# A change to a kernel

A Trainium2 kernel in raw Bass. Each change is traced through the code before it is run; then its result is given, and at the end why.

## The inputs

From the reference program:

~~~python
kernel_name = 'mk_gnn_resnorm_d2_gnn_r16_25a2c8'
~~~

The reference program's inputs, by name, type and shape:

~~~text
x: float32 [3125, 256]
src: int32 [103125]
dst: int32 [103125]
L0_gnn_Wq: float32 [256, 256]
L0_gnn_bq: float32 [256]
L0_gnn_Wk: float32 [256, 256]
L0_gnn_bk: float32 [256]
L0_gnn_Wv: float32 [256, 256]
L0_gnn_bv: float32 [256]
L0_gnn_Wp: float32 [256, 256]
L0_gnn_bp: float32 [256]
L0_gnn_ln_g: float32 [256]
L0_gnn_ln_b: float32 [256]
L0_gnn_W1: float32 [1024, 256]
L0_gnn_b1: float32 [1024]
L0_gnn_W2: float32 [256, 1024]
L0_gnn_b2: float32 [256]
L1_gnn_W_s: float32 [256, 256]
L1_gnn_W_t: float32 [256, 256]
L1_gnn_W_attn: float32 [1, 256]
L1_gnn_W_fc: float32 [256, 256]
L1_gnn_b_fc: float32 [256]
~~~

## The kernel

This version passes the check below. Parts that the changes do not touch are left out, as marked.

~~~python
from contextlib import ExitStack
import numpy as np
import concourse.bass as bass
from concourse import mybir
ALU = mybir.AluOpType
ACT = mybir.ActivationFunctionType
AX = mybir.AxisListType.X
F32 = mybir.dt.float32
BF16 = mybir.dt.bfloat16
I32 = mybir.dt.int32
I16 = mybir.dt.int16
P = 128
N_NODES = 3125
C = 256
H = 8
HD = C // H
FF = 4 * C
KC = C // P
NF = FF // P
E_DRAWN = 50000
N_EDGES = 2 * E_DRAWN + N_NODES
W = -(-N_NODES // P)
NP = W * P
FAKE = NP - 1
T = -(-N_EDGES // P)
TB = -(-T // P)
TPAD = TB * P
WN = N_NODES // W
G = 30
S = 10
THIRDS = G // S
PAIRS = G // 2
SLOTS = S // 2
FLIGHT = 5
AHEAD = 9
RING = 3
R = 2 * RING
HALVES = G // R
BLOCKS = -(-T // G)
PARTS = 3
PIECE = G // PARTS
SPAN = 2 * R
LOOKED = THIRDS * SPAN
# ... lines 44 to 54 stand in the diff
FAR_NODE = 100000.0
SPREAD = 60.0
assert W % NB == 0 and TPAD >= T + 2 * G and G == THIRDS * S and WN * W == N_NODES and VISITS > W * BLOCKS + 2
def build(nc, io):
    ctx = ExitStack()
    with ctx:
        def sb(name, shape, dt=F32):
            return ctx.enter_context(nc.sbuf_tensor("sb_" + name, shape, dt))
        def psum(name, shape, dt=F32):
            return ctx.enter_context(nc.psum_tensor("ps_" + name, shape, dt))
        def sem(name):
            return ctx.enter_context(nc.semaphore(name))
        def dram(name, shape, dt=F32):
# ... lines 68 to 79 stand in the diff
        iota_w = sb("iota_w", [P, P])
# ... lines 81 to 83 left out
        n_tab = sb("n_tab", [P, VISITS])
# ... lines 85 to 89 left out
        wqkv = sb("wqkv", [P, KC, 3 * C])
        wp = sb("wp", [P, KC, C])
        w1 = sb("w1", [P, KC, FF])
        w2 = sb("w2", [P, NF, C])
# ... lines 94 to 99 left out
        bfc = sb("bfc", [P, C])
# ... lines 101 to 108 stand in the diff
        src_hib = sb("src_hib", [P, TPAD], BF16)
        src_lob = sb("src_lob", [P, TPAD], BF16)
        e_all = sb("e_all", [P, TPAD])
        ring = sb("ring", [P, W, C])
# ... lines 113 to 120 stand in the diff
        dst_rows = early[:, 0:TPAD].bitcast(I32).rearrange("p (b e) -> p b e", b=TB)
# ... lines 122 to 129 left out
        past = early[0:W, visit_at:visit_at + VISITS]
# ... lines 131 to 136 left out
        wf = sb("wf", [1, 5, W])
# ... lines 138 to 144 stand in the diff
        drow = bits[:, 0:HALVES].bitcast(I16)
        away = bits[:, HALVES]
        lo_t = bits[:, 0:THIRDS]
        hi_g = bits[:, THIRDS:5].rearrange("p b j e -> p (b j e)")[:, 0:THIRDS * R * 3 * W].rearrange("p (c n) -> p c n", c=THIRDS)
        dst_g = sb("dst_g", [P, G])
        ex_g = sb("ex_g", [P, LOOKED])
        onehot = sb("onehot", [P, R, P])
# ... lines 152 to 161 stand in the diff
        xw, xm = xwm[:, 0], xwm[:, 1]
        xwm_flat = xwm[:].rearrange("p b s c -> p (b s c)")
        xs = msg[:].rearrange("p j c -> p (j c)")[:, 0:NB * C].rearrange("p (s c) -> p s c", s=NB)
        h0 = xm
        hn = sb("hn", [P, NB, C])
# ... lines 167 to 182 left out
        x1_rows = tr[:, 1].rearrange("p k n -> p (k n)")
        lo_row = msg[:].rearrange("p j c -> p (j c)")[:, 0:THIRDS * R * P // 2].bitcast(BF16).rearrange("p (c n) -> p c n", c=THIRDS)
        def slots_in(region, n):
            return region[:, 0:R * n].rearrange("p (j c) -> p j c", j=R)
# ... lines 187 to 195 stand in the diff
        hots_t = [xwm_flat[:, 0:G * P // 2].bitcast(BF16).rearrange("p (j n) -> p j n", j=G),
                  parts_f[:, kv_at:kv_at + G * P // 2].bitcast(BF16).rearrange("p (j n) -> p j n", j=G)]
# ... lines 198 to 204 stand in the diff
        denom = sb("denom", [P, 3, W])
# ... lines 206 to 210 left out
        px = psum("px", [P, 6, 512])
# ... lines 212 to 220 left out
        tables = sem("tables")
# ... lines 222 to 225 left out
        node_in = [sem(f"node_in{L}") for L in range(2)]
# ... lines 227 to 229 left out
        x1_row_in = sem("x1_row_in")
# ... lines 231 to 239 left out
        split_v = sem("split_v")
# ... lines 241 to 244 left out
        pool_seen = sem("pool_seen")
        slots_free = [sem(f"slots_free{L}") for L in range(3)]
# ... lines 247 to 252 left out
        expd = [sem(f"expd{L}") for L in range(2)]
# ... lines 254 to 264 left out
        na = sem("na")
        nt = sem("nt")
        npl = sem("npl")
# ... lines 268 to 273 stand in the diff
        t_ready = sem("t_ready")
        zs = sem("zs")
# ... lines 276 to 284 left out
        dpe = sem("dpe")
        fv = sem("fv")
        dsplit = sem("dsplit")
        sp_seen, act_seen = sem("sp_seen"), sem("act_seen")
        dve_seen = sem("dve_seen")
# ... lines 290 to 292 left out
        x_out = [sem(f"x_out{c}") for c in range(THIRDS)]
        x_in = [sem(f"x_in{c}") for c in range(THIRDS)]
        x1_back = [sem(f"x1_back{i}") for i in range(NB)]
# ... lines 296 to 298 left out
        lo_in = sem("lo_in")
# ... lines 300 to 328 left out
        FIELDS = {"tile": (0, T - 1), "node": (1, N_NODES - WN), "parity": (2, 1)}
# ... lines 330 to 342 left out
        def last_visit(eng):
            return eng.value_load(vtot[0:1, 1:2], min_val=W - 1, max_val=VISITS - 2)
        def visit_before(eng):
            return eng.value_load(vtot[0:1, 2:3], min_val=W - 2, max_val=VISITS - 3)
        def flight(p):
            return 2 * (p % RING), 2 * (p % RING) + 1
        def places(p):
            return slice(2 * (p % RING), 2 * (p % RING) + 2)
        def landed(eng, L, total, v, p):
            eng.wait_ge(gathered[p], (v + total) * 32 + 32 if L else v * 32 + 32)
        def pair(p):
            return slice(2 * (p % FLIGHT), 2 * (p % FLIGHT) + 2)
# ... lines 355 to 362 left out
        def proj_slots(p):
            return (proj_kept if streamed(p) else proj_narrow)[chunk(p)][:, in_half(p), :]
# ... lines 365 to 367 left out
        GATHERED = [[p for p in range(PAIRS) if not streamed(p) and chunk(p) == c] for c in range(THIRDS)]
        EARLY = (PAIRS + 1) // 2
        def flat(ap):
            return ap.rearrange("p o c -> p (o c)")
        def steps(names):
            return {n: i + 1 for i, n in enumerate(names)}
        def batch_steps(names):
            out, n = {}, 0
            for name in names:
                if name.endswith("*"):
                    for i in range(NB):
                        n += 1
                        out[name[:-1], i] = n
                else:
                    n += 1
# ... lines 383 to 389 stand in the diff
        DGS = steps(["shift", "dst", "gathered", "streamed"])
# ... lines 391 to 395 left out
        GTS = steps(["aggT", "y"])
# ... lines 397 to 403 stand in the diff
        late = px[:, 5, 0:C]
        tbank = [pa, pn]
        spare = parts[:].rearrange("p w a c -> p (w a c)").bitcast(F32)
# ... lines 407 to 413 stand in the diff
        block_ends = spare[0:NBLK, small_at:small_at + 2]
        block_diag = spare[0:NBLK, small_at + 2:small_at + 2 + 2 * NBLK].rearrange("p (a k) -> p a k", a=2)
# ... lines 416 to 426 left out
        hi_ex = spare_b[:, hi_at + 2 * G * W:hi_at + 5 * G * W].rearrange("p (a n j) -> p a n j", a=3, j=G)
        ex_parts = spare_b[:, hi_at + 5 * G * W:hi_at + 5 * G * W + 3 * G].rearrange("p (a j) -> p a j", a=3)
# ... lines 429 to 440 stand in the diff
                sp.dma_start(dst_ap, src_ap).then_inc(s_graph, 16)
# ... lines 442 to 453 left out
            for c in range(THIRDS):
                sp.sem_inc(x_out[c], 1)
# ... lines 456 to 462 stand in the diff
                def rows(tile, h):
# ... lines 464 to 471 stand in the diff
                        sp.sem_inc(sp_seen, 1)
                def features_out(v, tile, c):
                    fetched(v, STREAMED[c])
# ... lines 475 to 481 stand in the diff
                    sp.sem_inc(sp_seen, 1)
                    sp.wait_ge(y_stored, v * 16 + 1)
                    sp.sem_inc(sp_seen, 1)
                    sp.dma_start(y_rows[bass.ds(node, P), :], y_stage).then_inc(y_stored, 16)
                fetch, value = visit_registers(sp, f"sp{L}", "tile", "node", "parity")
                fetch(0)
                tile, node, parity = value()
# ... lines 489 to 554 left out
            sp.wait_ge(y_stored, total * 16 + 1)
            sp.sem_inc(sp_seen, 1)
            load_sums(0)
            def store_rows(it):
# ... lines 559 to 567 stand in the diff
                sp.sem_inc(sp_seen, 1)
                sp.dma_start(part_rows[bass.ds(it * (NB * P), NB * P), :, :].rearrange("(s p) a c -> p s (a c)", p=P),
                             parts[:, 0:NB].rearrange("p s a c -> p s (a c)")).then_inc(part_out, 16)
# ... lines 571 to 577 stand in the diff
                sp.wait_ge(nv, it * NV + NVS["h", NB - 1] + 1)
                sp.sem_inc(sp_seen, 1)
                load_sums(it + 1)
                sp.wait_ge(nv, it * NV + NVS["xs", NB - 1] + 1)
                sp.sem_inc(sp_seen, 1)
# ... lines 583 to 593 left out
            for c in range(THIRDS):
                sp.wait_ge(x_out[c], total * 16 + 1)
                sp.sem_inc(sp_seen, 1)
            sp.wait_ge(slots_free[1], total * PAIRS + PAIRS)
# ... lines 598 to 604 stand in the diff
            def low_rows(tile):
                sp.dma_start(lo_row, lo_rows[bass.ds(tile, LOOKED), :].rearrange("(c j) e -> c (j e)", c=THIRDS)[:, 0:R * P].partition_broadcast(P)).then_inc(lo_in, 16)
            def indices(tile, c):
                at, n = 2 * GATHERED[c][0], 2 * len(GATHERED[c])
# ... lines 609 to 615 stand in the diff
                sp.sem_inc(sp_seen, 1)
                sp.wait_ge(out_stored, v * 16 + 1)
                sp.sem_inc(sp_seen, 1)
                sp.dma_start(io["out"][bass.ds(node, WN), :], out_stage[0:WN, :]).then_inc(out_stored, 16)
            fetch, value = visit_registers(sp, "sp2", "tile")
            fetch(0)
            tile, = value()
            for c in (0, 1):
                indices(tile, c)
            low_rows(tile)
            features(0)
            sp.wait_ge(fv, FVS["den0"])
            for c in range(THIRDS):
# ... lines 629 to 637 left out
            def visit(v, earlier=None):
                fetch(v + 1)
                after, = value()
# ... lines 641 to 674 left out
        def _(pool):
# ... lines 676 to 680 left out
            total = visit_count(pool)
            def gather_pair(L, p, out, rows, done):
                for i in (0, 1):
                    pool.indirect_dma_start(
                        out=out[:, i, :], out_offset=None, in_=rows,
                        in_offset=bass.IndirectOffsetOnAxis(ap=idx[:, 2 * p + i:2 * p + i + 1], axis=0)).then_inc(done, 16)
# ... lines 687 to 692 stand in the diff
                        if p % SLOTS == 0:
# ... lines 694 to 696 left out
            def gathers_proj():
                with pool.Fori(0, total) as v:
# ... lines 699 to 704 stand in the diff
                        gather_pair(1, p, proj_slots(p), proj_rows if streamed(p) else narrow_rows, gathered[p])
# ... lines 706 to 748 left out
        def _(pe):
# ... lines 750 to 761 left out
            with pe.Fori(0, W // NB) as it:
                for s in range(NB):
# ... lines 764 to 768 left out
                    for k in range(KC):
                        mm = pe.matmul(px[:, b + 1, 0:C], xt[:, s, k, :], wqkv[:, k, 2 * C:3 * C], start=(k == 0), stop=(k == KC - 1))
                    mm.then_inc(xt_used, 1)
            pe.wait_ge(s_small, 16 * len(SMALL))
# ... lines 773 to 779 stand in the diff
                    pe.wait_ge(hot_t[L], v * HALVES + p // RING + 2)
# ... lines 781 to 791 stand in the diff
                pe.wait_ge(hot[0], v * PAIRS + p + 4)
                pe.wait_ge(slots_free[0], v * PAIRS + p + 1 + PAIRS)
# ... lines 794 to 797 left out
                into = pa if p < EARLY else px[:, FLIGHT]
                for i, j in enumerate(flight(p)):
                    mm = pe.matmul(into[:, 0:C + H], onehot[:, j, :], sums_in[:, 2 * (p % FLIGHT) + i, :], start=(p % EARLY == 0 and i == 0), stop=True,
# ... lines 801 to 811 left out
            def sums_projected(v):
                pe.wait_ge(wp_act, v * 2 + 2)
                for c in range(KC):
                    mm = pe.matmul(pn[:, C:2 * C], tr[:, 0, c, :], wp[:, c, :], start=(c == 0), stop=(c == KC - 1))
                mm.then_inc(wp_pe, 1)
            fetch, value = visit_registers(pe, "pe0", "parity")
            def visits(v, earlier=None, last=False):
                parity, = value()
                for p in range(PAIRS):
                    if not last and p + AHEAD == PAIRS:
                        fetch(v + 1)
# ... lines 823 to 831 stand in the diff
                        sums_transposed(earlier)
                    if earlier is not None and p == 11:
                        sums_projected(earlier)
            pe.wait_ge(q_ready, 1)
# ... lines 836 to 842 stand in the diff
            visits(last_visit(pe), visit_before(pe), last=True)
            sums_transposed(last_visit(pe))
            sums_projected(last_visit(pe))
            def transposed(bank, rows_s):
                for c in range(KC):
                    mm = pe.transpose(bank[:, c * P:(c + 1) * P], rows_s[:, c * P:(c + 1) * P], ident[:])
                mm.then_inc(nt, 1)
            with pe.Fori(0, W // NB) as it:
# ... lines 851 to 886 left out
                for s in range(NB):
                    after_act("x1T", s)
                    if s >= 4:
                        pe.wait_ge(ndot, it * NB + (s - 4) + 2)
                    for c in range(KC):
                        mm = pe.matmul(px[:, s % 4, :], tr[:, s, c, :], wst[:, c, :], start=(c == 0), stop=(c == KC - 1))
                    mm.then_inc(nt, 1)
# ... lines 894 to 927 stand in the diff
                    pe.wait_ge(gathered_x[p], v * 32 + 32)
                elif p == STREAMED[chunk(p)][0]:
                    pe.wait_ge(x_in[chunk(p)], v * 16 + 16)
                into = pa[:, 0:C] if p < EARLY else late
                for i in (0, 1):
                    mm = pe.matmul(into, weights[:, 2 * p + i, :], x_slots(p)[:, i, :], start=(i == 0 and p % EARLY == 0), stop=True,
# ... lines 934 to 977 left out
        def _(act):
# ... lines 979 to 1001 left out
            def node_distances(L, v, h):
                act.wait_ge(drow_in[L][h], v * 16 + 16)
                act.wait_ge(expd[L], v * PAIRS + (h + 1) * RING)
                act.sem_inc(act_seen, 1)
                act.activation(hots_t[L][:, half(h), :], drow[:, h], ACT.Abs, bias=nn_tab[:, bass.ds(v, 1)]).then_inc(far[L], 1)
            def node_onehots(L, v, h):
                act.wait_ge(far[L], v * HALVES + h + 2)
                act.activation(hots_t[L][:, half(h), :], hots_t[L][:, half(h), :], ACT.Relu, bias=1.0, scale=-1.0).then_inc(hot_t[L], 1)
# ... lines 1010 to 1078 left out
            def after_pe(it, name, s=None):
                act.wait_ge(nt, it * NT + NTS[name if s is None else (name, s)])
# ... lines 1081 to 1085 left out
            def batch(it, last=False):
# ... lines 1087 to 1091 left out
                for s in range(NB):
# ... lines 1093 to 1095 left out
                    for f in range(NF):
                        ins = act.activation(hid[:, s % 2, f, :], px[:, 2 * (s % 2) + f // 4, (f % 4) * P:(f % 4 + 1) * P], ACT.Gelu, bias=b1[:, f:f + 1])
                    ins.then_inc(na, 1)
                after_dve(it, "mv1", NB - 1)
                act.activation(rstd[:, 0, :], mv[:, :, 1], ACT.Sqrt, bias=eps[:, 0:1]).then_inc(na, 1)
                for s in range(NB):
                    after_pe(it, "x1T", s)
# ... lines 1103 to 1131 stand in the diff
            with act.Fori(0, total) as v:
                act.wait_ge(gt, v * GT + GTS["aggT"])
                act.copy(tr[:, 0], pn[:, 0:C].rearrange("p (k n) -> p k n", k=KC)).then_inc(ga, 1)
# ... lines 1135 to 1137 left out
        def _(dve):
            dve.sem_inc(qkv_out, 1)
            dve.memset(eps[:], EPS).then_inc(tables, 1)
# ... lines 1141 to 1147 stand in the diff
            dve.tensor_reduce(tile_lo[:], dst_rows, AX, ALU.min).then_inc(tables, 1)
            dve.tensor_reduce(tile_hi[:], dst_rows, AX, ALU.max).then_inc(tables, 1)
            dve.wait_ge(tables, 4)
# ... lines 1151 to 1161 left out
            dve.tensor_copy(src_f[:], src_i[:]).then_inc(tables, 1)
            dve.wait_ge(tables, 10)
            dve.tensor_scalar(dst_i[:], src_i[:], 7, None, ALU.arith_shift_right).then_inc(tables, 1)
            dve.wait_ge(tables, 12)
# ... lines 1166 to 1178 stand in the diff
                ins.then_inc(tables, 1)
                dve.wait_ge(tables, n)
# ... lines 1181 to 1242 left out
            def split(rows, width, base, stored):
                dve.wait_ge(part_out, stored * 16 + 1)
                dve.sem_inc(dve_seen, 1)
                for a in range(3):
                    dve.tensor_copy(parts[:, 0:NB, a, 0:width], rows).then_inc(split_v, 1)
                    dve.wait_ge(split_v, base + (2 * a + 1))
                    if a < 2:
                        dve.tensor_tensor(rows, rows, parts[:, 0:NB, a, 0:width], ALU.subtract).then_inc(split_v, 1)
                        dve.wait_ge(split_v, base + (2 * a + 2))
# ... lines 1252 to 1268 left out
            total = visit_count(dve)
            dve.sem_inc(summed, FLIGHT)
            dve.sem_inc(opened, 1)
            dve.sem_inc(mul1, FLIGHT)
            dve.sem_inc(slots_free[0], PAIRS)
            dve.sem_inc(slots_free[1], PAIRS)
# ... lines 1275 to 1281 stand in the diff
                dve.wait_ge(expd[0], v * PAIRS + p + 1 + PAIRS)
                landed(dve, 0, total, v, p)
# ... lines 1284 to 1343 left out
            for step in FINISH:
                finish(last_visit(dve), step)
# ... lines 1346 to 1352 stand in the diff
                for s in range(NB):
                    if n:
                        dve.wait_ge(nv, at(it, "xs", s))
                    dve.bn_stats(stats[:, s], rows[s]).then_inc(nv, 1)
# ... lines 1357 to 1372 left out
            def batch(it, last=False):
# ... lines 1374 to 1378 left out
                dve.wait_ge(x1_in, it * 16 + 1)
                for s in range(NB):
                    dve.tensor_scalar(hn[:, s], xs[:, s], mv[:, s, 0:1], rstd[:, 1, s:s + 1], ALU.subtract, ALU.mult).then_inc(nv, 1)
# ... lines 1382 to 1396 stand in the diff
            batch(W // NB - 1, last=True)
            dve.wait_ge(na, (W // NB) * NA)
# ... lines 1399 to 1403 left out
            def weighed(v, step):
                def done(name):
                    dve.wait_ge(dsplit, v * len(DS) + DS[name])
                if step == "high":
                    t0 = visit_value(dve, "tile", v)
# ... lines 1409 to 1416 left out
                if step in ("left1", "left2"):
                    a = int(step[-1])
                    done(f"part{a - 1}")
# ... lines 1420 to 1468 stand in the diff
                some = e_all[:, bass.ds(t0, G)]
                dve.tensor_tensor(some, some, dots[:, 2], ALU.add).then_inc(zs, 1)
                dve.wait_ge(zs, at("added"))
                dve.sem_inc(dve_seen, 1)
# ... lines 1473 to 1483 left out
            dve.tensor_reduce(rng[:, 0:1], e_all[:, 0:T], AX, ALU.max).then_inc(ev, 1)
# ... lines 1485 to 1491 stand in the diff
            dve.tensor_tensor(dots[:, 1, 0:1], rng_all[:, 0:1], rng_all[:, 1:2], ALU.add).then_inc(ev, 1)
            dve.wait_ge(ev, 3)
            dve.tensor_scalar(slow_i[:], dots[0:1, 1, 0:1], SPREAD, None, ALU.is_gt).then_inc(ev, 1)
# ... lines 1495 to 1499 left out
            count, pen, masked, m_edge = dots[:, 2, 0:1], stage[:, 0:2].rearrange("p j c -> p (j c)")[:, 0:T], \
# ... lines 1501 to 1591 left out
                def at(name):
                    return v * GV + GVS[name]
# ... lines 1594 to 1707 left out
~~~

## The check

Each version is built for the chip and then run in the instruction-level simulator with its race detector on. The run must end, and the outputs must be finite and agree with the reference within bounds. A version can fail by a data race, a semaphore race, a deadlock, NaN or inf, wrong values, a read of memory that it has not written, or a refusal by the build. The simulator fills memory that was never written with NaN and refuses most reads of bytes that still belong to an earlier tile. The race detector takes semaphore waits and drains, with what follows from them, as order. Queue order serves between TensorE's matmuls and transposes, except in the row-tile case below; on another engine it does not order a compute instruction's write after an earlier compute instruction's read, whatever the distance. It also counts as data races, when nothing orders them, two engines on one PSUM bank and 32-partition quadrant, reads included; two matmuls from different row tiles of one tiling mode into one bank and quadrant; and two Pool instructions in which different Q7 cores both read or both write the same 16 partitions, the cores being counted from each operand's start partition. A wait on an engine's compute instruction covers its earlier compute instructions. Most reads of SBUF or PSUM bytes last written under another tensor's name are refused, padding included.

## Change 1, to the kernel above

~~~diff
--- before.py
+++ after.py
@@ -44,11 +44,12 @@
 STREAM = (R, R, R)
 VISITS = 678
 LOW = 512
-CW = C + 2
-ROW = CW + C
+ROW = 2 * C
 NB = 5
 EPS = 1e-5
 SLOPE = 0.2
+EVEN = (1.0 + SLOPE) / 2.0
+ODD = (1.0 - SLOPE) / 2.0
 CLIP = 10.0 * float(HD) ** 0.5
 SCORE_SCALE = 1.0 / float(HD) ** 0.5
 FAR = 3.0e38
@@ -68,12 +69,12 @@
             return nc.dram_tensor(name, shape, dt, kind="Internal").ap()
         kv_rows = dram("kv_rows", [NP, 2 * C])
         proj_rows = dram("proj_rows", [NP, ROW])
-        narrow_rows = dram("narrow_rows", [NP, CW])
+        narrow_rows = dram("narrow_rows", [NP, C])
         lo_rows = dram("lo_rows", [TPAD, P], BF16)
         x_edges = dram("x_edges", [P, TPAD * C])
         feat_rows = dram("feat_rows", [NP, C])
         dst_short = dram("dst_short", [TPAD, P], I16)
-        part_rows = dram("part_rows", [NP, 3, CW], BF16)
+        part_rows = dram("part_rows", [NP, 3, C], BF16)
         y_rows = dram("y_rows", [NP, C])
         iota = sb("iota", [P, P])
         iota_b = sb("iota_b", [P, P], BF16)
@@ -101,8 +102,7 @@
         lng = sb("lng", [P, KC])
         lnb = sb("lnb", [P, KC])
         attn = sb("attn", [P, C])
-        attn_lo = sb("attn_lo", [P, C])
-        attn_hi = sb("attn_hi", [P, C])
+        attn_sign = sb("attn_sign", [P, C])
         eps = sb("eps", [P, 1])
         ndst_f = sb("ndst_f", [P, TPAD])
         src_f = sb("src_f", [P, TPAD])
@@ -113,8 +113,8 @@
         wide = sb("wide", [P, 2 * NB, C + H])
         x1 = ring[:]
         y_batch = wide[:, 0:NB, 0:C]
-        target = wide[:, NB:2 * NB, 0:CW]
-        parts = sb("parts", [P, W, 3, CW], BF16)
+        target = wide[:, NB:2 * NB, 0:C]
+        parts = sb("parts", [P, W, 3, C], BF16)
         visit_parts = parts[:, NB:NB + 2]
         ring_flat = ring[:].rearrange("p w c -> p (w c)")
         early = ring_flat
@@ -138,7 +138,7 @@
         cols = sb("cols", [W, 2])
         vtab = sb("vtab", [1, 3 * VISITS], I32)
         vtot = sb("vtot", [1, 3], I32)
-        slots = sb("slots", [P, 2 * R * CW])
+        slots = sb("slots", [P, 2 * R * C])
         stage = slots[:, 0:6 * 2 * C].rearrange("p (j c) -> p j c", j=6)
         idx = sb("idx", [P, G], I32)
         bits = sb("bits", [P, HALVES + 1, R, P], BF16)
@@ -152,10 +152,11 @@
         prod = sb("prod", [P, 3, 2 * C])
         score = sb("score", [P, FLIGHT, 2, H])
         msg = sb("msg", [P, R, C + H])
-        zbuf = wide[:, :, 0:CW]
+        zbuf = wide[:, :, 0:C]
         sums_in = wide
+        unread = onehot[:].rearrange("p j e -> p (j e)").bitcast(BF16).rearrange("p (j c) -> p j c", j=R)
         dots = sb("dots", [P, 3, G])
-        low_dots = sb("low_dots", [P, 2, G])
+        lines = sb("lines", [P, G])
         den = sb("den", [P, 3, H])
         agg = sb("agg", [P, C + H])
         xwm = sb("xwm", [P, 2, NB, C])
@@ -187,9 +188,9 @@
         def of(weights):
             return weights[:].rearrange("p k n -> p (k n)")
         proj_kept = [slots_in(ring_flat[:, 0:R * ROW], ROW), slots_in(ring_flat[:, R * ROW:2 * R * ROW], ROW), slots_in(slots, ROW)]
-        proj_narrow = [slots_in(of(w1), CW), slots_in(of(w2), CW), slots_in(xwm_flat, CW)]
+        proj_narrow = [slots_in(of(w1), C), slots_in(of(w2), C), slots_in(xwm_flat, C)]
         parts_f = parts[:].rearrange("p w a c -> p (w a c)").bitcast(F32)
-        kv_at = (NB + 2) * 3 * CW // 2 + 11
+        kv_at = (NB + 2) * 3 * C // 2 + 11
         kv_rooms = [ring_flat[:, 0:6 * 4 * C], slots[:, 0:3 * 4 * C], parts_f[:, kv_at:kv_at + 6 * 4 * C]]
         kv_pairs = [room[:, i * 4 * C:(i + 1) * 4 * C].rearrange("p (j c) -> p j c", j=2) for room, n in zip(kv_rooms, (6, 3, 6)) for i in range(n)]
         assert len(kv_pairs) == PAIRS
@@ -198,7 +199,7 @@
         x_streamed = [slots_in(slots, C), slots_in(slots[:, R * C:2 * R * C], C), slots_in(of(w1), C)]
         x_gathered = [slots_in(of(w2), C), slots_in(xwm_flat, C), slots_in(of(wqkv), C)]
         hid = stage[:, 0:4, :].rearrange("p (b f) n -> p b (f n)", b=2).rearrange("p b (f n) -> p b f n", n=P)
-        row = wqkv[:].rearrange("p k n -> p (k n)")[:, 0:NB * CW].rearrange("p (s c) -> p s c", s=NB)
+        row = wqkv[:].rearrange("p k n -> p (k n)")[:, 0:NB * C].rearrange("p (s c) -> p s c", s=NB)
         stats = sb("stats", [P, NB, 6])
         mv = sb("mv", [P, NB, 2])
         rstd = sb("rstd", [P, 2, NB])
@@ -268,6 +269,8 @@
         x1_in = sem("x1_in")
         na0 = sem("na0")
         ndot = sem("ndot")
+        lined = sem("lined")
+        attended = sem("attended")
         wp_pe = sem("wp_pe")
         wp_act = sem("wp_act")
         proj_stored = sem("proj_stored")
@@ -383,7 +386,7 @@
                     out[name] = n
             return out, n
         NVS, NV = batch_steps(["st0*", "mv0*", "rs0", "h*", "xs*", "st1*", "mv1*", "rs1", "x1*"])
-        NAS, NA = batch_steps(["hT*", "hid*", "sqrt1", "x1T*", "rows*"])
+        NAS, NA = batch_steps(["hT*", "hid*", "sqrt1", "x1T*"])
         NTS, NT = batch_steps(["hT*", "hid0", "hid1", "mlp0", "hid2", "mlp1", "hid3", "mlp2", "hid4", "mlp3", "mlp4", "x1T*", "proj*"])
         NPS, NPL = batch_steps(["xy", "xm", "xr", "xrb"])
         NDS = steps(["acc", "shift", "den0", "den1", "den2", "agg"])
@@ -397,7 +400,7 @@
         GT = len(GTS)
         FVS = steps(["iota", "dsum", "den0", "den1", "den2", "recip0", "rest0", "recip1", "rest1", "recip2", "lane", "hi", *(f"feat{i}" for i in range(NB))])
         SPLITS = 5
-        ZS = steps(["dots", "low", "masked", "kept", "added"])
+        ZS = steps(["dst", "above", "inside", "both", "masked", "kept", "added"])
         DS = steps(["ex", "part0", "left1", "part1", "left2", "part2"])
         feats = ring
         weights = parts[:].rearrange("p w a c -> p (w a c)").bitcast(F32)[:, 0:G * P].rearrange("p (j n) -> p j n", j=G)
@@ -407,7 +410,7 @@
         node_max = spare[:, 0:NP]
         node_max_all = spare[:, NP:2 * NP]
         spare_b = parts[:].rearrange("p w a c -> p (w a c)")
-        free_at, NBLK = (NB + 2) * 3 * CW // 2 + P, BLOCKS * PARTS
+        free_at, NBLK = (NB + 2) * 3 * C // 2 + P, BLOCKS * PARTS
         ones = spare[:, free_at - P:free_at]
         block_rows = spare[0:NBLK, free_at:free_at + PIECE * P].bitcast(I32)
         small_at = free_at + PIECE * P
@@ -429,12 +432,12 @@
         ex_at = -(-(hi_at + 5 * G * W + 3 * G) // 32) * 16
         ex_v, kept, left0, left1, left2 = [spare[:, ex_at + i * G:ex_at + (i + 1) * G] for i in range(5)]
         lefts = [left0, left1, left2]
-        assert ex_at + 5 * G <= W * 3 * CW // 2
+        assert ex_at + 5 * G <= W * 3 * C // 2
         GRAPH = [(src_i[:], io["src"]), (dst_i[:], io["dst"]), (dst_rows, io["dst_r"].rearrange("(b p) e -> p b e", p=P)),
                  (src_rows, io["src_r"].rearrange("(b p) e -> p b e", p=P)),
                  (block_rows, io["dst_r"][0:BLOCKS * G, :].rearrange("(k t) e -> k (t e)", t=PIECE))]
         GRAPH_ALL = 16 * len(GRAPH)
-        TABLES = {"blocks": 24, "linked": 54, "past": 56, "read": 57}
+        TABLES = {"blocks": 23, "linked": 53, "past": 55, "read": 56}
         @block.sync
         def _(sp):
             for dst_ap, src_ap in GRAPH:
@@ -456,7 +459,6 @@
             sp.wait_ge(vtab_done, 1)
             total = visit_count(sp)
             def edge_pass(L):
-                width = CW if L else C
                 all_parts = (L + 1) * (W // NB) * 16 + 1
                 def indices(tile, c):
                     sp.dma_start(idx[:, c * S:(c + 1) * S], io["src"][:, bass.ds(tile + c * S, S)]).then_inc(idx_in[L][c], 16)
@@ -464,8 +466,8 @@
                     sp.dma_start(drow[:, h].rearrange("p j e -> p (j e)"),
                                  dst_short[bass.ds(tile + h * R, R), :].rearrange("j e -> (j e)").partition_broadcast(P)).then_inc(drow_in[L][h], 16)
                 def node_parts(node, parity):
-                    sp.dma_start(visit_parts[:, bass.ds(parity, 1), :, 0:width].rearrange("p o a c -> p (o a) c"),
-                                 part_rows[bass.ds(node, P), :, 0:width]).then_inc(node_in[L], 16)
+                    sp.dma_start(visit_parts[:, bass.ds(parity, 1)].rearrange("p o a c -> p (o a c)"),
+                                 part_rows[bass.ds(node, P)].rearrange("n a c -> n (a c)")).then_inc(node_in[L], 16)
                 def fetched(v, pairs):
                     for p in pairs:
                         landed(sp, L, total, v, p)
@@ -475,7 +477,7 @@
                     sp.wait_ge(x_out[c - 1], v * 16 + (17 if c else 1))
                     sp.sem_inc(sp_seen, 1)
                     sp.dma_start(x_edges[:, bass.ds((tile + c * SPAN) * C, STREAM[c] * C)].rearrange("p (j c) -> p j c", j=STREAM[c]),
-                                 proj_kept[c][:, 0:STREAM[c], CW:ROW]).then_inc(x_out[c], 16)
+                                 proj_kept[c][:, 0:STREAM[c], C:ROW]).then_inc(x_out[c], 16)
                 def products_out(v):
                     node = visit_value(sp, "node", v)
                     sp.wait_ge(wp_act, v * 2 + 3)
@@ -559,9 +561,7 @@
                 for s in range(NB):
                     sp.wait_ge(ndot, it * NB + s + 2)
                     sp.sem_inc(sp_seen, 1)
-                    sp.wait_ge(na, it * NA + NAS["rows", s])
-                    sp.sem_inc(sp_seen, 1)
-                    sp.dma_start(proj_rows[bass.ds(it * (NB * P) + s * P, P), 0:CW], row[:, s]).then_inc(proj_stored, 16)
+                    sp.dma_start(proj_rows[bass.ds(it * (NB * P) + s * P, P), 0:C], row[:, s]).then_inc(proj_stored, 16)
                     sp.dma_start(narrow_rows[bass.ds(it * (NB * P) + s * P, P), :], row[:, s]).then_inc(proj_stored, 16)
             def store_parts(it):
                 sp.wait_ge(split_v, (W // NB + it) * SPLITS + SPLITS + 1)
@@ -571,7 +571,7 @@
             def keep(it):
                 sp.wait_ge(nv, it * NV + NVS["x1", NB - 1] + 1)
                 sp.sem_inc(sp_seen, 1)
-                sp.dma_start(proj_rows[bass.ds(it * (NB * P), NB * P), CW:ROW].rearrange("(s p) c -> p s c", p=P), hn[:]).then_inc(x1_in, 16)
+                sp.dma_start(proj_rows[bass.ds(it * (NB * P), NB * P), C:ROW].rearrange("(s p) c -> p s c", p=P), hn[:]).then_inc(x1_in, 16)
             with sp.Fori(0, W // NB - 1) as it:
                 sp.wait_ge(npl, it * NPL + NPS["xr"] + 1)
                 sp.sem_inc(sp_seen, 1)
@@ -598,7 +598,7 @@
             sp.sem_inc(sp_seen, 1)
             for i in range(NB):
                 some = slice(i * W // NB, (i + 1) * W // NB)
-                sp.dma_start(x1[:, some], proj_rows[i * W // NB * P:(i + 1) * W // NB * P, CW:ROW].rearrange("(w p) c -> p w c", p=P)).then_inc(x1_back[i], 16)
+                sp.dma_start(x1[:, some], proj_rows[i * W // NB * P:(i + 1) * W // NB * P, C:ROW].rearrange("(w p) c -> p w c", p=P)).then_inc(x1_back[i], 16)
             def stream(tile, c):
                 sp.dma_start(x_streamed[c][:, 0:STREAM[c], :],
                              x_edges[:, bass.ds((tile + c * SPAN) * C, STREAM[c] * C)].rearrange("p (j c) -> p j c", j=STREAM[c])).then_inc(x_in[c], 16)
@@ -609,7 +609,7 @@
                 sp.dma_start(idx[:, at:at + n], io["src"][:, bass.ds(tile + at, n)]).then_inc(idx_in[2][c], 16)
             def features(v):
                 node = visit_value(sp, "node", v)
-                sp.dma_start(x1_rows, proj_rows[bass.ds(node, P), CW:ROW]).then_inc(x1_row_in, 16)
+                sp.dma_start(x1_rows, proj_rows[bass.ds(node, P), C:ROW]).then_inc(x1_row_in, 16)
             def output_out(v):
                 node = visit_value(sp, "node", v)
                 sp.wait_ge(gv, v * GV + GV)
@@ -687,6 +687,9 @@
             def slot_free(L, v, p):
                 pool.wait_ge(slots_free[L], v * PAIRS + p + 1)
                 pool.sem_inc(pool_seen, 1)
+            def expanded(L, v, p):
+                pool.wait_ge(expd[L], v * PAIRS + p + PAIRS)
+                pool.sem_inc(pool_seen, 1)
             def gathers_kv():
                 with pool.Fori(0, total) as v:
                     for p in range(PAIRS):
@@ -699,6 +702,7 @@
                     for p in range(PAIRS):
                         if p % SLOTS == 0:
                             pool.wait_ge(idx_in[1][p // SLOTS], v * 16 + 16)
+                            expanded(1, v, p)
                         if p == STREAMED[chunk(p)][0]:
                             pool.wait_ge(x_out[chunk(p)], v * 16 + 1)
                         slot_free(1, v, p)
@@ -773,7 +777,7 @@
             pe.wait_ge(s_const, CONST_ALL)
             pe.wait_ge(vtab_done, 1)
             total = visit_count(pe)
-            def expand(L, width, parity, v, p):
+            def expand(L, parity, v, p):
                 if p == 0:
                     pe.wait_ge(node_in[L], v * 16 + 16)
                 if p % RING == 0:
@@ -781,11 +785,11 @@
                 if L == 0:
                     pe.wait_ge(mul1, v * PAIRS + p + 1)
                 else:
-                    pe.wait_ge(slots_free[1], v * PAIRS + p + 1 + PAIRS - RING)
+                    pe.wait_ge(slots_free[1], v * PAIRS + p + 1 + PAIRS - FLIGHT)
                 for i in (0, 1):
-                    into = px[:, p % FLIGHT, i * C:i * C + width] if L == 0 else px[:, 2 * (p % RING) + i, 0:width]
+                    into = px[:, p % FLIGHT, i * C:(i + 1) * C]
                     for a in range(3):
-                        mm = pe.matmul(into, hots_t[L][:, 2 * p + i, :], flat(visit_parts[:, bass.ds(parity, 1), a, 0:width]),
+                        mm = pe.matmul(into, hots_t[L][:, 2 * p + i, :], flat(visit_parts[:, bass.ds(parity, 1), a, :]),
                                        start=(a == 0), stop=(a == 2))
                 mm.then_inc(expd[L], 1)
             def sum_pair(v, p, earlier):
@@ -823,9 +827,9 @@
                         after, = value()
                     sum_pair(v, p, earlier)
                     if p + AHEAD < PAIRS:
-                        expand(0, C, parity, v, p + AHEAD)
+                        expand(0, parity, v, p + AHEAD)
                     elif not last:
-                        expand(0, C, after, v + 1, p + AHEAD - PAIRS)
+                        expand(0, after, v + 1, p + AHEAD - PAIRS)
                     if earlier is not None and p == 4:
                         sums_carried(earlier)
                     if earlier is not None and p == 6:
@@ -836,7 +840,7 @@
             fetch(0)
             parity, = value()
             for p in range(AHEAD):
-                expand(0, C, parity, 0, p)
+                expand(0, parity, 0, p)
             visits(0)
             with pe.Fori(0, total - 2) as u:
                 visits(pe.snap(u + 1), u)
@@ -894,34 +898,36 @@
             def denominators(v, g):
                 if g == 0:
                     pe.wait_ge(dv, v + 1)
-                for j in range(g * R, (g + 1) * R):
+                for j in range(g * THIRDS, (g + 1) * THIRDS):
                     mm = pe.matmul(pn[:, 0:3 * W], lo_hot[:, :, j], hi_ex[:, :, :, j].rearrange("p a n -> p (a n)"),
                                    start=False, stop=True, skip_group_check=True)
-                mm.then_inc(dpe, 1)
+                if g == S - 1:
+                    mm.then_inc(dpe, 1)
             def top_transposed():
                 pe.wait_ge(shift_set, 1)
                 pe.transpose(pa[0:1, 0:P], top[:, 0:1], ident[:]).then_inc(shift_pe, 1)
             def top_spread():
                 pe.wait_ge(shift_set, 2)
                 pe.matmul(pa[:, P:P + 1], ones_row[:], top[0:1, 1:2], start=True, stop=True).then_inc(shift_pe, 1)
-            def scored(v, earlier=None, second=False):
+            def scored(v, before=None, second=False):
                 parity = visit_value(pe, "parity", v)
                 for p in range(PAIRS):
-                    expand(1, CW, parity, v, p)
-                    if second and p == 2:
+                    expand(1, parity, v, p)
+                    if second and p == 7:
                         top_transposed()
-                    if second and p == 4:
+                    if second and p == 9:
                         top_spread()
-                    if earlier is not None and p >= PAIRS - HALVES:
-                        denominators(earlier, p - (PAIRS - HALVES))
+                    if before is not None and 3 <= p < 3 + S:
+                        denominators(before, p - 3)
             pe.wait_ge(t_ready, 1)
             pe.matmul(pn[:, 0:3 * W], zeros[:, 0:P], zeros[:, P:P + 3 * W], start=True, stop=True, skip_group_check=True)
             scored(0)
-            scored(1, 0, second=True)
+            scored(1, second=True)
             with pe.Fori(0, total - 2) as u:
-                scored(pe.snap(u + 2), pe.snap(u + 1))
-            for g in range(HALVES):
-                denominators(last_visit(pe), g)
+                scored(pe.snap(u + 2), u)
+            for v in (visit_before(pe), last_visit(pe)):
+                for g in range(S):
+                    denominators(v, g)
             def sum_rows(v, p):
                 pe.wait_ge(hot[1], v * PAIRS + p + 1)
                 if not streamed(p):
@@ -1103,29 +1109,43 @@
                     act.copy(tr[:, s], tbank[s % 2][:, 0:C].rearrange("p (k n) -> p k n", k=KC)).then_inc(na, 1)
                 if not last:
                     first_roots(it + 1)
-                for s in range(NB):
-                    after_pe(it, "proj", s)
-                    act.wait_ge(proj_stored, it * (32 * NB) + 1)
-                    act.copy(row[:, s, 0:C], px[:, s % 4, 0:C])
-                    act.copy(target[:, s, 0:C], px[:, s % 4, C:2 * C]).then_inc(na, 1)
             first_roots(0)
             with act.Fori(0, W // NB - 1) as it:
                 batch(it)
             batch(W // NB - 1, last=True)
-            def node_half(v):
-                for h in range(HALVES):
-                    node_distances(1, v, h)
-                    if h:
-                        node_onehots(1, v, h - 1)
-                node_onehots(1, v, HALVES - 1)
+            def lined_up(v, p):
+                act.wait_ge(slots_free[1], v * PAIRS + p + 1 + PAIRS)
+                act.sem_inc(act_seen, 1)
+                act.wait_ge(attended, v * PAIRS + p + 1)
+                for i in (0, 1):
+                    act.activation(unread[:, 2 * (p % RING) + i], zbuf[:, 2 * (p % FLIGHT) + i, :], ACT.Identity, accum_out=lines[:, 2 * p + i:2 * p + i + 1])
+                act.activation(msg[:, places(p), 0:C], zbuf[:, pair(p), :], ACT.Abs).then_inc(lined, 1)
             def score_exps(v):
                 act.wait_ge(zs, v * len(ZS) + ZS["masked"])
                 act.wait_ge(shift_set, 3)
                 act.activation(ex_v, dots[:, 2], ACT.Exp, bias=shift[:, 0:1]).then_inc(den_ex, 1)
-            node_half(0)
-            with act.Fori(0, total - 1) as u:
-                node_half(act.snap(u + 1))
-                score_exps(u)
+            def scored(v, after=None, earlier=None):
+                for p in range(PAIRS):
+                    if p == 0 and earlier is not None:
+                        act.wait_ge(zs, earlier * len(ZS) + ZS["both"])
+                        act.sem_inc(act_seen, 1)
+                    lined_up(v, p)
+                    if earlier is not None and p == 6:
+                        score_exps(earlier)
+                    if after is not None and p % RING == 1 and p > 1:
+                        node_distances(1, after, p // RING - 1)
+                    if after is not None and p % RING == 2 and p > 2:
+                        node_onehots(1, after, p // RING - 1)
+                if after is not None:
+                    node_distances(1, after, HALVES - 1)
+                    node_onehots(1, after, HALVES - 1)
+            for h in range(HALVES):
+                node_distances(1, 0, h)
+                node_onehots(1, 0, h)
+            scored(0, 1)
+            with act.Fori(0, total - 2) as u:
+                scored(act.snap(u + 1), act.snap(u + 2), u)
+            scored(last_visit(act), earlier=visit_before(act))
             score_exps(last_visit(act))
             act.wait_ge(ev, 5)
             act.activation(e_all[:], e_all[:], ACT.Exp, bias=shift[:, 0:1]).then_inc(ea, 1)
@@ -1141,7 +1161,6 @@
             dve.memset(zeros[:], 0.0).then_inc(tables, 1)
             dve.memset(ones, 1.0)
             dve.memset(ones_row[:], 1.0)
-            dve.memset(parts[:, 0:NB, :, C:CW], 0.0)
             dve.memset(agg[:], 0.0)
             dve.wait_ge(s_graph, GRAPH_ALL)
             dve.wait_ge(s_small, 16 * len(SMALL))
@@ -1166,13 +1185,13 @@
             dve.tensor_copy(src_hi[:], dst_i[:]).then_inc(tables, 1)
             dve.wait_ge(tables, 13)
             dve.scalar_tensor_tensor(out=src_lob[:], in0=src_hi[:], scalar=float(-P), in1=src_f[:], op0=ALU.mult, op1=ALU.add).then_inc(tables, 1)
-            dve.tensor_scalar(attn_lo[:], attn[:], SLOPE, None, ALU.mult).then_inc(tables, 1)
-            dve.tensor_scalar(attn_hi[:], attn[:], 1.0 - SLOPE, None, ALU.mult).then_inc(tables, 1)
+            dve.tensor_scalar(attn_sign[:], attn[:], 0.0, 2.0 * ODD, ALU.is_gt, ALU.mult).then_inc(tables, 1)
             dve.memset(e_all[:], 0.0).then_inc(tables, 1)
-            dve.memset(target[:, :, C + 1:C + 2], 1.0).then_inc(tables, 1)
+            dve.wait_ge(tables, 15)
+            dve.tensor_scalar(attn_sign[:], attn_sign[:], -ODD, None, ALU.add).then_inc(tables, 1)
             dve.tensor_copy(src_hib[:], src_hi[:]).then_inc(tables, 1)
             dve.tensor_copy(iota_b[:], iota[:]).then_inc(tables, 1)
-            n = 20
+            n = 19
             def link(ins):
                 nonlocal n
                 n += 1
@@ -1275,7 +1294,8 @@
             dve.sem_inc(expd[0], PAIRS)
             dve.sem_inc(wp_act, 1)
             dve.sem_inc(expd[1], PAIRS)
-            dve.sem_inc(dpe, HALVES)
+            dve.sem_inc(dpe, 1)
+            dve.sem_inc(attended, RING)
             dve.sem_inc(proj_stored, 1)
             dve.sem_inc(y_stored, 1)
             def products(v, p):
@@ -1346,7 +1366,7 @@
             dve.sem_inc(nv, 1)
             dve.sem_inc(ndot, 1)
             dve.sem_inc(x1_in, 1)
-            dve.memset(row[:, :, C + 1:C + 2], 0.0).then_inc(split_v, 1)
+            dve.sem_inc(split_v, 1)
             def at(it, name, s=None):
                 return it * NV + NVS[name if s is None else (name, s)] + 1
             def statistics(it, rows, n):
@@ -1382,15 +1402,14 @@
                 if not last:
                     dve.wait_ge(nv, at(it, "x1", NB - 1))
                     first_norm(it + 1)
-                dve.memset(target[:, :, C + 1:C + 2], 1.0)
+                dve.wait_ge(proj_stored, it * (32 * NB) + 1)
+                dve.sem_inc(dve_seen, 1)
                 for s in range(NB):
-                    dve.wait_ge(na, it * NA + NAS["rows", s])
-                    dve.scalar_tensor_tensor(out=prod[:, 0, 0:C], in0=px[:, s % 4, 0:C], scalar=1.0, in1=attn_lo[:], op0=ALU.mult, op1=ALU.mult,
-                                             accum_out=row[:, s, C:C + 1])
-                    dve.scalar_tensor_tensor(out=prod[:, 1, 0:C], in0=px[:, s % 4, C:2 * C], scalar=1.0, in1=attn_lo[:], op0=ALU.mult, op1=ALU.mult,
-                                             accum_out=target[:, s, C:C + 1]).then_inc(ndot, 1)
-                    dve.wait_ge(ndot, it * NB + s + 2)
-                split(target, CW, (W // NB + it) * SPLITS + 1, W // NB + it)
+                    dve.wait_ge(nt, it * NT + NTS["proj", s])
+                    dve.tensor_tensor(row[:, s], px[:, s % 4, 0:C], attn[:], ALU.mult)
+                    dve.tensor_tensor(target[:, s], px[:, s % 4, C:2 * C], attn[:], ALU.mult).then_inc(ndot, 1)
+                dve.wait_ge(ndot, it * NB + NB + 1)
+                split(target, C, (W // NB + it) * SPLITS + 1, W // NB + it)
             first_norm(0)
             with dve.Fori(0, W // NB - 1) as it:
                 batch(it)
@@ -1420,49 +1439,61 @@
                     dve.tensor_tensor(lefts[a], lefts[a - 1], ex_parts[:, a - 1], ALU.subtract).then_inc(dsplit, 1)
                 if step == "low":
                     t0 = visit_value(dve, "tile", v)
-                    dve.wait_ge(dpe, v * HALVES + HALVES)
+                    dve.wait_ge(dpe, v + 1)
                     dve.tensor_tensor(lo_hot, low_iota, src_lob[:, bass.ds(t0, G)].unsqueeze(1).broadcast_to([P, P, G]), ALU.is_equal)
                 if step == "spread":
                     done("part2")
                     dve.wait_ge(dh, v + 1)
                     dve.tensor_tensor(hi_ex, hi_hot.unsqueeze(1).broadcast_to([P, 3, W, G]),
                                       ex_parts.unsqueeze(2).broadcast_to([P, 3, W, G]), ALU.mult).then_inc(dv, 1)
-            WEIGHED = {1: ["low"], 3: ["ex"], 4: ["part0"], 5: ["left1"], 6: ["part1", "high"], 7: ["left2", "part2", "spread"]}
+            WEIGHED = {7: ["ex"], 8: ["part0"], 9: ["left1", "low"], 10: ["part1", "high"], 11: ["left2"], 12: ["part2", "spread"]}
             def scored(v, earlier=None, second=False):
                 t0 = visit_value(dve, "tile", v)
                 def rows(p):
                     dve.wait_ge(expd[1], v * PAIRS + p + 1 + PAIRS)
                     landed(dve, 1, total, v, p)
-                    dve.tensor_tensor(zbuf[:, pair(p), :], px[:, places(p), 0:CW], proj_slots(p)[:, :, 0:CW], ALU.add).then_inc(slots_free[1], 1)
+                    dve.tensor_tensor(zbuf[:, pair(p), :], px[:, p % FLIGHT, :].rearrange("p (j c) -> p j c", j=2),
+                                      proj_slots(p)[:, :, 0:C], ALU.add).then_inc(slots_free[1], 1)
                 def attend(p):
-                    dve.wait_ge(slots_free[1], v * PAIRS + p + 1 + PAIRS)
-                    dve.tensor_copy(low_dots[:, :, 2 * p:2 * p + 2].rearrange("p c j -> p j c"), zbuf[:, pair(p), C:CW])
+                    dve.wait_ge(lined, v * PAIRS + p + 1)
                     for i in (0, 1):
-                        ins = dve.scalar_tensor_tensor(out=prod[:, p % 3, i * C:i * C + C], in0=zbuf[:, 2 * (p % FLIGHT) + i, 0:C], scalar=0.0, in1=attn_hi[:],
-                                                       op0=ALU.max, op1=ALU.mult, accum_out=dots[:, 0, 2 * p + i:2 * p + i + 1])
-                    if p == PAIRS - 1:
-                        ins.then_inc(zs, 1)
+                        ins = dve.scalar_tensor_tensor(out=prod[:, p % 3, i * C:i * C + C], in0=msg[:, 2 * (p % RING) + i, 0:C], scalar=1.0, in1=attn_sign[:],
+                                                       op0=ALU.mult, op1=ALU.mult, accum_out=dots[:, 0, 2 * p + i:2 * p + i + 1])
+                    ins.then_inc(attended, 1)
+                def at(name):
+                    return v * len(ZS) + ZS[name]
+                def inside(step):
+                    if step == "dst":
+                        dve.tensor_scalar(dst_g[:], ndst_f[:, bass.ds(t0, G)], -1.0, n_tab[:, bass.ds(v, 1)], ALU.mult, ALU.subtract).then_inc(zs, 1)
+                    if step == "above":
+                        dve.wait_ge(zs, at("dst"))
+                        dve.tensor_scalar(dots[:, 1], dst_g[:], 0.0, None, ALU.is_ge).then_inc(zs, 1)
+                    if step == "inside":
+                        dve.wait_ge(zs, at("above"))
+                        dve.scalar_tensor_tensor(out=dots[:, 1], in0=dst_g[:], scalar=float(WN - 1), in1=dots[:, 1],
+                                                 op0=ALU.is_le, op1=ALU.mult).then_inc(zs, 1)
                 rows(0)
+                rows(1)
                 for p in range(PAIRS):
-                    if p + 1 < PAIRS:
-                        rows(p + 1)
+                    if p + 2 < PAIRS:
+                        rows(p + 2)
                     attend(p)
-                    if second and p == 0:
+                    if p < 3:
+                        inside(("dst", "above", "inside")[p])
+                    if second and p == 3:
                         dve.wait_ge(shift_pe, 1)
                         dve.tensor_reduce(top[0:1, 1:2], pa[0:1, 0:P], AX, ALU.max).then_inc(shift_set, 1)
-                    if second and p == 2:
+                    if second and p == 5:
                         dve.wait_ge(shift_pe, 2)
                         dve.tensor_scalar(shift[:], pa[:, P:P + 1], -1.0, None, ALU.mult).then_inc(shift_set, 1)
                     if earlier is not None:
                         for step in WEIGHED.get(p, []):
                             weighed(earlier, step)
-                def at(name):
-                    return v * len(ZS) + ZS[name]
-                dve.wait_ge(zs, at("dots"))
-                dve.tensor_tensor(dots[:, 1], dots[:, 0], low_dots[:, 0], ALU.add).then_inc(zs, 1)
-                dve.wait_ge(zs, at("low"))
-                dve.tensor_tensor(dots[:, 2], dots[:, 1], low_dots[:, 1], ALU.mult).then_inc(zs, 1)
-                dve.tensor_copy(kept, low_dots[:, 1]).then_inc(zs, 1)
+                dve.wait_ge(attended, v * PAIRS + PAIRS + RING)
+                dve.scalar_tensor_tensor(out=dots[:, 0], in0=lines[:], scalar=EVEN, in1=dots[:, 0], op0=ALU.mult, op1=ALU.add).then_inc(zs, 1)
+                dve.wait_ge(zs, at("both"))
+                dve.tensor_tensor(dots[:, 2], dots[:, 0], dots[:, 1], ALU.mult).then_inc(zs, 1)
+                dve.tensor_copy(kept, dots[:, 1]).then_inc(zs, 1)
                 dve.wait_ge(zs, at("kept"))
                 if earlier is None:
                     dve.tensor_reduce(top[:, 0:1], dots[:, 2], AX, ALU.max).then_inc(shift_set, 1)
@@ -1485,7 +1516,7 @@
             dve.tensor_reduce(dots[:, 0, 0:1], e_all[:, 0:T], AX, ALU.min).then_inc(sv, 1)
             dve.wait_ge(sv, 2)
             dve.tensor_scalar(rng[:, 1:2], dots[:, 0, 0:1], -1.0, None, ALU.mult).then_inc(ev, 1)
-            dve.wait_ge(dpe, total * HALVES + HALVES)
+            dve.wait_ge(dpe, total + 1)
             dve.sem_inc(dve_seen, 1)
             dve.tensor_reduce(dsum[:], pn[:, 0:3 * W].rearrange("p (a w) -> p w a", a=3), AX, ALU.add).then_inc(fv, 1)
             dve.wait_ge(ep, 1)
~~~

### Trace

**Step 1. The hunks.**
- Constants: CW is gone, ROW = 512, and EVEN/ODD are added.
- DRAM: narrow_rows and part_rows are C wide.
- SBUF: attn_sign replaces attn_lo/attn_hi. target, parts, zbuf and slots narrow to C. `unread` is a view of onehot. `lines` [P,30] replaces low_dots.
- Views: proj_narrow, kv_at, row and free_at follow C.
- Semaphores: lined and attended are added. NA loses rows*, ZS has seven steps, and TABLES drops by one.
- SP: widths change, and the `rows` wait before the projection stores goes.
- Pool: `expanded` waits on expd[1].
- PE: layer 1 expands into px bank p % 5. Denominators run two visits late in ten groups, with one dpe increment per visit.
- ACT: the copies into row/target are removed. lined_up, which writes unread, lines and msg, is added, and node_half is interleaved.
- DVE: projections are multiplied by attn. attend reads msg, masks are made from dst_g, and WEIGHED is rescheduled.

**Step 2. Spaces and views.** slots holds 2·6·256 = 3072 floats. stage needs 6·512 = 3072, the kv room 3·1024 = 3072 and proj_kept 6·512 = 3072, so all are exact. ring has 6400, and its kv room and its two proj_kept views each need 6144. parts as float has 25·3·256/2 = 9600. kv_at = 7·384+11 = 2699, plus 6144 is 8843, which fits. onehot holds 768 floats = 1536 bf16 = 6·256, so `unread` reshapes. The totals shrink.

**Step 3. Table counts.** After 13 come src_lob 14, attn_sign 15, e_all 16, the second attn_sign 17, src_hib 18 and iota_b 19. This matches `n = 19`. The in-place attn_sign update sits behind `dve.wait_ge(tables, 15)`.

**Step 4. Arithmetic.** With z = attn·x, leaky(x)·attn = 0.6z + 0.4·sign(attn)·|z|. attn_sign is 2·ODD−ODD = ODD for positive attn and −ODD otherwise. The final operation adds EVEN·lines. The values agree. The mask uses dst_g between 0 and WN−1, which replaces the former ones column.

**Step 5. Projection batches.** DVE overwrites row only after `proj_stored >= it*160+1`, which is every store of earlier batches. target is rewritten after the previous split's last wait. Each SP store waits for ndot it·5+s+2, and the initial value is 1. For s = 4, PE waits on ndot before reusing bank 0. The ACT copies and their `rows` increments leave together with the waits on them. This part holds.

**Step 6. PE banks in layer 1.** Can expand(p) overwrite a bank that is still being read? It waits for slots_free[1] >= v·15+p+11. With 15 initial increments, that means global pair p−5 has been added. Bank p % 5 was last read by exactly that pair. The pn and pa banks are separate, so no collision arises.

**Step 7. Scoring handshake.** attended starts at 3. lined_up(p) waits for v·15+p+1, so attend(p−3) has finished. attend(p−3) itself waited for lined, which covers ACT's earlier writes to the same unread and msg slots. zbuf pair p % 5 is rewritten by rows(p), issued just after attend(p−3). attend(p−3) followed lined(p−3), so ACT's reads of pair p−5 are ordered through the earlier lined waits. lines of the next visit waits at p = 0 for zs "both". For DVE the final operation waits for attended v·15+18, which is attend(14). No race is found within the loop.

**Step 8. Progress.** For visit 1, PE reaches top_transposed after expand(7), which needs rows(2). DVE stops at p = 3 having done rows(5). top_spread follows expand(9), needing rows(4), and DVE has rows(7) by then. "low" at p = 9 of visit v+1 (earlier = v) waits for dpe v+1. PE supplies that at p = 12 of the same visit, when denominators(v−1) ends. expand(12) needs rows(7), and DVE has done rows(11). ACT's last node_distances waits for expansions up to 14, which do not need that ACT work. The final dpe is total+1, as waited. No cycle is visible.

**Step 9. zs steps.** dst, above, inside, both, masked, kept and added give 1 to 7. dots[:,1] and dots[:,0] are rewritten only after the "kept" wait. Sound.

**Step 10. Who else owns msg?** The scoring pass now has ACT write `msg[:, places(p), 0:C]` and DVE read it in attend. `lo_row` is a view of the same bytes: the first 3·6·128/2 = 1152 floats, 4608 bytes per partition. With a slot stride of 264 floats, it covers slots 0 to 3 whole and 96 floats of slot 4.

The writer is `low_rows(tile)`, an SP DMA. What precedes its first call? SP runs `sp.wait_ge(slots_free[1], total * PAIRS + PAIRS)`, the x1_back loads, `fetch(0)`, `value()`, the two `indices` calls, then `low_rows(tile)`. This stretch is printed without a gap apart from function definitions. The wait on fv "den0" comes only after low_rows and features(0). The fetch helper is left out. Its calls concern the visit table.

**Step 11. The last visit with numbers.** slots_free[1] begins at 15 and gains one per `rows(p)`. In the last visit the add of rows(14) brings it to 15·total+15, exactly SP's threshold. rows(14) is issued at loop index 12, before attend(12). So attend(12), attend(13) and attend(14) are issued after the increment that releases SP. Their msg slots are 0–1, 2–3 and 4–5.

On ACT, lined_up(14) waits for that same final slots_free value and then writes slots 4–5. That is concurrent with the released SP. The DMA writes slots 0 to 4 of msg on all 128 partitions. DVE's reads of slots 0–3 and ACT's write of slot 4 have no wait toward SP.

**Step 12. Can another wait close it?** The x_out waits concern stores of gathered features, released by the landed rows and not by attend. x1_back is not waited for by SP here, and it would not cover attend either. Hidden lines 583–593 stand before the slots_free wait. A wait there on the last attended or zs count, or on a later count that covers them, would be needed, and the printed lines show none. Before the change, scoring left msg alone, so the slots_free wait was enough for lo_row. The new use of msg outgrows it.

**Step 13. Remaining places.** onehot has no early DMA writer in the printed third-pass start. The indices calls write idx, whose gathers had landed before rows(14). x1_back writes ring, whose layer-1 rows were read by the adds that slots_free counts. The Pool `expanded` waits ask only for pair p−1's expansion and close no cycle.

**Step 14. Weighing.** Build, progress and values look sound. The forecast is a data race on msg/lo_row at the end of the scoring pass: SP's first low_rows DMA against the last visit's DVE reads and ACT writes. The missing order does not depend on the schedule. The reservation is the elided SP lines.

Verdict before the run: it fails with a data race (chance of passing: 9 in 100).

### Result

The version failed with a data race.

~~~text
RaceCondition: Single-core race (core 0)
WRITE(sb_msg) without proper synchronization with prior op READ(sb_msg) which is DVE instruction #3850, but this WRITE is only synchronized with DVE instructions through #3849. The current op is SDMA packets on HWDGE queue of SP (qSPDynamicHW) engines 0,1,2,3,4,5,6,7,8,9,10,11,12,13,14,15 (#730 on engine 0).
Prior Instruction I-8386 : DVE TensorScalarPtr wait:S[lined]>=R[DVE_tmp_8383] out=[dt.float32@sb_prod_set:[[1536, 128], [1, 256]], dt.float32@sb_dots_set+24:[[90, 128], [1, 1]]] in=[dt.float32@sb_msg_set:[[1584, 128], [1, 256]], 1, dt.float32@sb_attn_sign_set:[[256, 128], [1, 256]]] op0=AluOpType.mult reverse0=False op1=AluOpType.mult reverse1=False apply_transpose=False is_tensor_scalar_addr=False is_scalar_tensor_tensor=True is_tensor_tensor_scan=False negate_second_output=False 
Current Instruction I-1230 :  SP DMACopy out=[dt.bfloat16@sb_msg_set:[[3168, 128], [768, 3], [1, 768]], R64[SP_bcreg0_lo:SP_bcreg0_hi]] in=[dt.bfloat16@lo_rows_set:R[SP_tmp_1228][[0, 128], [1536, 3], [1, 768]], R64[SP_bcreg0_lo:SP_bcreg0_hi]] queue=qSPDynamicHW mode=Copy oob_is_err=True cce_op=AluOpType.bypass single_packet=False ant_dge_precooked=True  update:S[lo_in]+=16
~~~

## Trying a fix

Steps 10 to 12 found this fault. `sb_dots_set+24` in DVE #3850 is attend(12)'s first read, of msg slot 0; SP's #730 is the `lo_in` DMA, ordered only through #3849. SP needs the last `attended` count, 3 + 15·total, which through `lined` also covers ACT.

~~~diff
--- before.py
+++ after.py
@@ -623,4 +623,6 @@
             for c in (0, 1):
                 indices(tile, c)
+            sp.wait_ge(attended, total * PAIRS + RING)
+            sp.sem_inc(sp_seen, 1)
             low_rows(tile)
             features(0)
~~~

The last attend raises `attended` to exactly total * PAIRS + RING and itself waited for ACT's final msg write, so SP's DMA follows both. Scoring needs nothing from SP after this point, so no cycle arises, and no later increment exists. The remaining risk is a second fault in the third pass, which the stopped run never reached, with many of its lines left out. Chance of passing: 84 in 100.

The patched version passed the check.

The run confirms that waiting on `attended` at `total * PAIRS + RING` before `low_rows(tile)` orders the DMA, and no second fault showed in the third pass; the patched version was not run on a chip. It cures the fault and keeps the whole change. It gives up the overlap of SP's first `low_rows` and `features(0)` with attends 12 to 14; `features(0)` is held only by standing after the wait.

## Why change 1 failed

The deciding rule comes from the code and the message: an increment orders nothing issued after it, so the `slots_free[1]` count that `rows(14)` completes says nothing of the attends behind it. Before the change, scoring left msg alone, and the add count was enough for `lo_row`.

A chip is exposed as well: the Trainium skill's architecture page says engines run in parallel, synchronize only through semaphores, and that unsynced access to the same memory is a real hazard. Actual corruption there was not run.

The trace in hindsight. The forecast was right, with the right cause. Steps 10 and 11 decided it, and recounting confirms both.

Step 9 is false as worded: dots[:,1] and dots[:,0] "are rewritten only after the "kept" wait". Within the visit "inside" rewrites dots[:,1] and "both" rewrites dots[:,0], steps 3 and 4, while "kept" is step 6; the order there comes from the "above" and `attended` waits.

Step 12 left lines 583–593 open; the message settles that no wait there covers the read. Step 8 rested on DVE's left-out `scored` calls. The patched version's pass supports its finding of no deadlock. The ACT write of slot 4 is a likely further pair, not named by the message, and the repair orders it.

To carry over. When a change gives a scratch buffer a new reader or writer in one pass, find every view of those bytes in the passes before and after it. Check that each conflicting pair of accesses is ordered, directly or through other waits. A count that was raised by an instruction issued before the new access does not cover that access.
